# A change to a kernel

A Trainium2 kernel in raw Bass. Each change is traced through the code before it is run; then its result is given, and at the end why.

## The inputs

The reference program's inputs, by name, type and shape:

~~~text
x: float32 [64, 256, 256]
ctx_1024: float32 [64, 77, 256]
g_xattn: float32 [1]
g_ffn: float32 [1]
L0_xattn_Wq: float32 [256, 256]
L0_xattn_Wkv: float32 [256, 512]
L0_xattn_Wfc: float32 [256, 256]
L0_xattn_fc_b: float32 [256]
L0_xattn_qn_w: float32 [64]
L0_xattn_kn_w: float32 [64]
L0_ffn_Wr: float32 [8, 256]
L0_ffn_We: float32 [8, 256, 256]
~~~

## The kernel

This version passes the check below. Parts that the changes do not touch are left out, as marked.

~~~python
from contextlib import ExitStack
import concourse.bass as bass
from concourse import mybir
F32 = mybir.dt.float32
F32R = mybir.dt.float32r
BF16 = mybir.dt.bfloat16
ALU = mybir.AluOpType
ACT = mybir.ActivationFunctionType
AX = mybir.AxisListType
P = 128
B, LQ, D = 64, 256, 256
LK = 77
H, DH = 4, 64
E, TOPK = 8, 2
CAP = int(LQ * TOPK / E * 1.5) + 1
EPS = 1e-5
KC = D // P
BP = 2
PAIRS = B // BP
SUB = LQ // P
T = BP * SUB
# ... lines 22 to 24 left out
CTX_ROWS = B * LK
BLOCKS = -(-CTX_ROWS // P)
LOAD = 4
# ... lines 28 to 33 stand in the diff
def v_pieces():
    for h in range(H):
        row = h * LK
        while row < (h + 1) * LK:
# ... lines 38 to 41 left out
class Pair:
    def __init__(self, j, c):
        self.n = 2 * j + c
        self.half = j + c // 2
        self.parity = c % 2
class Signal:
    def __init__(self, sem, per_pair, unit=1):
        self.sem, self.per_pair, self.unit = sem, per_pair, unit
    def at(self, pair, k=None):
        return (pair.n * self.per_pair + (self.per_pair if k is None else k)) * self.unit
    def before(self, pair, back=1):
# ... lines 53 to 56 left out
def build(nc, x, ctx_in, g_xattn, g_ffn, Wq, Wkv, Wfc, fc_b, qn_w, kn_w, Wr, We, out):
    es = ExitStack()
    with es:
        def sb(name, shape, dt=F32):
            return es.enter_context(nc.sbuf_tensor(name, shape, dt))
        def bank(name):
            return es.enter_context(nc.psum_tensor(name, [P, 512], F32))
        def sem(name):
            return es.enter_context(nc.semaphore(name))
        def sig(name, per_pair, unit=1):
            return Signal(sem(name), per_pair, unit)
        x_v = x.rearrange("(n b) (q s) d -> n q b (s d)", b=BP, s=SUB)
# ... lines 69 to 77 stand in the diff
        first_weight = sb("first_weight", [P, E])
        minus_half = sb("minus_half", [P, 2 * 8])
        tanh_g = sb("tanh_g", [P, 2])
        bias_bc = sb("bias_bc", [P, D])
        bias_g = sb("bias_g", [P, D])
        qk_w = sb("qk_w", [P, 3])
        stage = sb("stage", [P, 2, E * D])
        stage_r = sb("stage_r", [P, KC, E])
        wq = sb("wq", [P, 2, KC, D], F32R)
        wkv = sb("wkv", [P, 2, KC, 2 * D], F32R)
        wfc = sb("wfc", [P, 2, KC, D], F32R)
        wr = sb("wr", [P, KC, 2, E], F32R)
        we = sb("we", [P, 2, KC, E * D], F32R)
        x_sb = sb("x_sb", [P, 2, T, D])
        ctx_sb = sb("ctx_sb", [P, CTX_HELD, D])
# ... lines 93 to 97 left out
        xn1 = sb("xn1", [P, T, D])
# ... lines 99 to 104 stand in the diff
        k_ve = sb("k_ve", [P, 2, H])
        k_r = sb("k_r", [P, 2, H])
        kn = k_sq
        kT_sb = sb("kT_sb", [P, 3, KC, P])
        kd = sb("kd", [P, BP, KC, 2, LK])
        v_nat = sb("v_nat", [P, V_HELD, 2, D], F32R)
# ... lines 111 to 140 left out
        both = sb("both", [P, T, E], BF16)
# ... lines 142 to 152 left out
        bkA, bkB, bkC, bkD, bkE, bkF = (bank(f"bk{c}") for c in "ABCDEF")
        bkM = [bank("bkM0"), bank("bkM1")]
        lgT_ps = bkC[0:2 * E, :]
        lg_ps = bkC[:, 0:T * 2 * E].rearrange("p (t a e) -> p t a e", a=2, e=E)
# ... lines 157 to 165 stand in the diff
        x2T_bank = [bkF, bkC]
        ROUTE_HALF, GAP_STEP, ROUTE_STEPS = 7, 9, 14
        w_in = sem("w_in")
        stage_in = [sem(f"stage_in{n}") for n in range(6)]
        stage_used = sem("stage_used")
        const_ready = sem("const_ready")
        tanh_ready = sem("tanh_ready")
        hi_ready = sem("hi_ready")
        setup_v = sem("setup_v")
# ... lines 175 to 180 stand in the diff
        rstd1_done = sig("rstd1_done", 1)
# ... lines 182 to 187 left out
        cT_ps, cT_hi, cT_lo = sem("cT_ps"), sem("cT_hi"), sem("cT_lo")
        kv_ps = sem("kv_ps")
        k_sq_done, k_ss_done, k_ve_done, k_r_done = sem("k_sq_done"), sem("k_ss_done"), sem("k_ve_done"), sem("k_r_done")
        kn_done = sem("kn_done")
        v_hi, v_lo = sem("v_hi"), sem("v_lo")
        kT_ps, kT_copied = sem("kT_ps"), sem("kT_copied")
        v_stored = [sem(f"v_stored{i}") for i in range(V_HELD)]
        kT_stored = [sem(f"kT_stored{i}") for i in range(K_HELD)]
# ... lines 196 to 214 left out
        pT_lo = sig("pT_lo", T)
# ... lines 216 to 245 left out
        weights = [
            (chunked(stage[:, 0, KC * D:3 * KC * D], 2 * D), Wkv.rearrange("(k p) f -> p k f", p=P), None, wkv),
            (chunked(stage[:, 0, 0:KC * D], D), Wq.rearrange("(k p) f -> p k f", p=P), None, wq),
            (chunked(stage[:, 0, 3 * KC * D:4 * KC * D], D), Wfc.rearrange("(k p) f -> p k f", p=P),
             tanh_g[:, 0:1], wfc),
            (stage_r[:], Wr.rearrange("e (k p) -> p k e", p=P), None,
# ... lines 252 to 254 left out
        FRONT_WEIGHTS = 4
        UNGATED = 2
        STAGE0_USERS = 3
        SLOTS = T * E // 2
        def block_rows(c):
# ... lines 260 to 269 stand in the diff
            return o_bank[b][:].rearrange("p (m q) -> p m q", m=KC)
# ... lines 271 to 274 left out
        def product(out, pairs):
            terms = [(l[a], r[b]) for l, r in pairs for a, b in SPLIT_TERMS]
            for i, (l, r) in enumerate(terms):
                mm = nc.tensor.matmul(out, l, r, start=(i == 0), stop=(i == len(terms) - 1))
            return mm
        ZEROS, BIAS_G, SETUP_V = 3, 4, 5
# ... lines 281 to 295 left out
        def _(sp):
            def load(pair):
                for used in (xb_done, xn1_done):
                    sp.wait_ge(used.sem, used.before(pair, 2))
                    sp.sem_inc(waits_alone, 1)
                sp.dma_start(x_sb[:, pair.parity].rearrange("p (b s) d -> p b (s d)", b=BP),
                             x_v[pair.n]).then_inc(x_in[pair.parity], 16)
            def load_weights(ns):
                for n in ns:
                    view, src = weights[n][0:2]
                    if n == len(weights) - 1:
                        sp.wait_ge(stage_used, STAGE0_USERS)
                    if src.shape[-1] == E:
                        with nc.allow_non_contiguous_dma("router weights, once"):
                            for k in range(KC):
                                sp.dma_start(view[:, k], src[:, k]).then_inc(stage_in[n], 16)
                    else:
                        sp.dma_start(view, src).then_inc(stage_in[n], 16)
            def load_ctx(g):
# ... lines 315 to 331 stand in the diff
                                 (bias_bc[:], fc_b.partition_broadcast(P)),
                                 (qk_w[0:DH, 0:1], qn_w.rearrange("(d o) -> d o", o=1)),
                                 (qk_w[DH:P, 0:1], qn_w.rearrange("(d o) -> d o", o=1)),
# ... lines 335 to 376 stand in the diff
                    h = slice(j * DH, (j + 1) * DH)
                    for m in range(KC):
                        sp.dma_start(kd[h, :, m, j], kT_of[f.n][h, :, m]).then_inc(kd_in.sem, 16)
            def put_v(f):
                sp.wait_ge(o_ps.sem, o_ps.before(f))
                sp.sem_inc(waits_alone, 1)
                for block, row, k, n, h in V_PIECES:
                    for a in range(2):
                        sp.dma_start(vf[row:row + n, a * BP:(a + 1) * BP, block, (h % 2) * DH:(h % 2 + 1) * DH].bitcast(F32),
                                     v_of[f.n][k:k + n, a, :, h * DH:(h + 1) * DH]).then_inc(v_put.sem, 16)
            def store(pair, b):
                for t in range(b * SUB, (b + 1) * SUB):
                    sp.wait_ge(y_done[t].sem, y_done[t].at(pair))
                    sp.sem_inc(waits_alone, 1)
                sp.dma_start(out_v[pair.n][:, b], y[:, b * SUB:(b + 1) * SUB].rearrange("p s d -> p (s d)")
                             ).then_inc(y_out[b].sem, 16)
# ... lines 393 to 411 stand in the diff
        @block.gpsimd
        def _(pool):
            pool.memset(ident[:], 0.0).then_inc(const_ready, 1)
# ... lines 415 to 428 left out
            def ln1(f):
                pool.wait_ge(var1_done.sem, var1_done.at(f))
                pool.wait_ge(xn1_done.sem, xn1_done.before(f))
                pow_m_half(rstd1[:], ve1[:], T, P).then_inc(rstd1_done.sem, 1)
            def make_xb(f, t):
                pool.wait_ge(setup_v, BIAS_G)
                pool.wait_ge(x1_done.sem, x1_done.before(f))
                nc.gpsimd.tensor_tensor(xb[:, t], x_sb[:, f.parity, t], bias_g[:], ALU.add
                                        ).then_inc(xb_done.sem, 1)
# ... lines 438 to 441 left out
            def k_rsqrt(c):
                rows, at = block_rows(c), c % 2
                pool.wait_ge(k_ss_done, c + 1)
                nc.gpsimd.tensor_scalar(k_ve[0:rows, at], k_ss[0:rows, at], 1.0 / DH, EPS, ALU.mult, ALU.add
                                        ).then_inc(k_ve_done, 1)
                pool.wait_ge(k_ve_done, c + 1)
# ... lines 448 to 458 stand in the diff
                pow_m_half(q_r[:].rearrange("p t h -> p (t h)")[:, half], q_ve[:, half], SUB * H, P
                           ).then_inc(q_r_done.sem, 1)
            def normalise(f, t):
                pool.wait_ge(p_inv_done.sem, p_inv_done.at(f, t + 1))
                pr = probs[:, t, 0:HK].rearrange("p (h k) -> p h k", k=LK)
                nc.gpsimd.tensor_tensor(pr, pr, p_inv[:, t].unsqueeze(2).to_broadcast([P, H, LK]), ALU.mult
                                        ).then_inc(probs_done.sem, 1)
# ... lines 466 to 480 left out
            def slots(m, p, f):
                if f:
                    ln1(f)
                if m:
# ... lines 485 to 490 stand in the diff
                    make_xb(f, 0)
                    q_rsqrt(f, 0)
                    q_rsqrt(f, 1)
                    make_xb(f, 1)
# ... lines 495 to 498 left out
                    normalise(f, 2)
                    normalise(f, 3)
                if m:
# ... lines 502 to 519 stand in the diff
                for t in range(T):
                    normalise(f, t)
# ... lines 522 to 528 left out
        def _(act):
            def gates():
                act.wait_ge(w_in, 16 * 7)
                nc.scalar.activation(tanh_g[:], tanh_g[:], ACT.Tanh).then_inc(tanh_ready, 1)
                act.wait_ge(tanh_ready, 1)
            def weights_hi(ns):
                for n in ns:
                    view, src, scale, w = weights[n]
                    act.wait_ge(stage_in[n], 16 * (KC if src.shape[-1] == E else 1))
                    if scale is None:
                        nc.scalar.activation(w[:, 0], view, ACT.Copy).then_inc(hi_ready, 1)
                    else:
                        nc.scalar.activation(w[:, 0], view, ACT.Copy, scale=scale).then_inc(hi_ready, 1)
            def copy(dst, src, **kw):
                return nc.scalar.activation(dst, src, ACT.Copy, **kw)
            def ln1(f):
                act.wait_ge(shift1_done.sem, shift1_done.at(f))
                act.wait_ge(xT_ps.sem, xT_ps.before(f))
                act.wait_ge(qT_ps.sem, qT_ps.before(f))
                for t in range(T):
                    nc.scalar.activation(xn1[:, t], x_sb[:, f.parity, t], ACT.Identity,
                                         scale=rstd1[:, t:t + 1], bias=shift1[:, t:t + 1]
                                         ).then_inc(xn1_done.sem, 1)
            def ln2(p):
                act.wait_ge(shift2_done.sem, shift2_done.at(p))
                act.wait_ge(x2T_ps.sem, x2T_ps.before(p))
                for t in range(T):
                    nc.scalar.activation(xn2[:, t], x1[:, p.parity, t], ACT.Identity,
                                         scale=rstd2[:, t:t + 1], bias=shift2[:, t:t + 1]
                                         ).then_inc(xn2_done.sem, 1)
            def ctx_hi(c):
                rows, at = block_rows(c), c % 2
                act.wait_ge(cT_ps, c + 1)
# ... lines 562 to 577 stand in the diff
                act.wait_ge(kT_ps, c + 1)
# ... lines 579 to 599 stand in the diff
                    if i >= 2:
# ... lines 601 to 610 stand in the diff
                copy(xT[:, 0, k], front_bank(f, k)[:]).then_inc(xT_hi.sem, 1)
# ... lines 612 to 653 left out
            def experts(m, c):
# ... lines 655 to 658 left out
                for i in range(2):
                    e = 2 * (c % (E // 2)) + i
                    ins = nc.scalar.activation(a_out[:, t % 2, (e // 4) * 2 + i],
                                               bkM[1][:, i * D:(i + 1) * D], ACT.Copy,
                                               scale=gate[:, m.parity, t, e:e + 1])
                ins.then_inc(a_ready.sem, 1)
            def chunk(k, m, p):
                pair, c = chunk_of(k, m, p)
                if pair:
                    experts(pair, c)
            def slot(k, m, p, f):
# ... lines 670 to 679 stand in the diff
                        xT_part(f, 0)
# ... lines 681 to 692 left out
                        q_part(f, 0)
# ... lines 694 to 699 stand in the diff
                        q_part(f, 1)
# ... lines 701 to 725 left out
                if k == 15:
                    chunk(k, m, p)
# ... lines 728 to 743 stand in the diff
                xT_part(g, 1)
# ... lines 745 to 754 stand in the diff
# ... lines 755 to 772 left out
        def _(dve):
# ... lines 774 to 776 left out
            def gated_constants():
                dve.wait_ge(tanh_ready, 1)
                nc.vector.tensor_scalar(bias_g[:], bias_bc[:], tanh_g[:, 0:1], None, ALU.mult
                                        ).then_inc(setup_v, 1)
                nc.vector.scalar_tensor_tensor(out=qk_w[:, 2:3], in0=qk_w[:, 0:1], scalar=float(DH) ** -0.5,
                                               in1=qk_w[:, 1:2], op0=ALU.mult, op1=ALU.mult
                                               ).then_inc(setup_v, 1)
            def weights_lo(ns):
                for n in ns:
                    view, _, scale, w = weights[n]
                    dve.wait_ge(hi_ready, n + 1)
                    if scale is None:
                        nc.vector.tensor_tensor(w[:, 1], view, w[:, 0].bitcast(F32), ALU.subtract
                                                ).then_inc(stage_used, 1)
                    else:
                        nc.vector.scalar_tensor_tensor(out=w[:, 1], in0=view, scalar=scale,
# ... lines 793 to 799 stand in the diff
                                               op0=ALU.mult, op1=ALU.subtract).then_inc(stage_used, 1)
            def lo(dst, src, hi):
                return nc.vector.tensor_tensor(dst, src, hi.bitcast(F32), ALU.subtract)
            def layernorm_stats(pair, src, stats, mv, ve, stats_done, var_done, tiles):
                for t in tiles:
                    nc.vector.bn_stats(stats[:, t], src[:, t]).then_inc(stats_done.sem, 1)
                for t in tiles:
                    dve.wait_ge(stats_done.sem, stats_done.at(pair, t + 1))
                    dve.sem_inc(waits_alone, 1)
# ... lines 809 to 812 left out
            def ln1(f):
                dve.wait_ge(x_in[f.parity], 16 * f.half + 16)
                dve.wait_ge(xn1_done.sem, xn1_done.before(f))
                layernorm_stats(f, x_sb[:, f.parity], stats1, mv1, ve1, stats1_done, var1_done, range(T))
# ... lines 817 to 819 left out
            def ln1_shift(f):
                dve.wait_ge(rstd1_done.sem, rstd1_done.at(f))
                shift(mv1, rstd1, shift1[:]).then_inc(shift1_done.sem, 1)
            def ln2_shift(p):
                dve.wait_ge(rstd2_done.sem, rstd2_done.at(p))
                shift(mv2, rstd2, shift2[:]).then_inc(shift2_done.sem, 1)
# ... lines 826 to 837 left out
            def ctx_lo(c):
# ... lines 839 to 845 stand in the diff
# ... lines 846 to 848 left out
                nc.vector.tensor_reduce(k_ss[0:rows, c % 2], k_sq[0:rows, c % 3].rearrange("k (h d) -> k h d", d=DH),
# ... lines 850 to 882 stand in the diff
# ... lines 883 to 904 left out
            def inverse(f, t):
                dve.wait_ge(exp_done.sem, exp_done.at(f, t + 1))
                nc.vector.reciprocal(p_inv[:, t], p_sum[:, t]).then_inc(p_inv_done.sem, 1)
# ... lines 908 to 999 left out
            def chunk(k, m, p):
                pair, c = chunk_of(k, m, p)
                if pair:
                    experts(pair, c)
            def slot(k, m, p, f):
                if k == 0:
                    if p:
                        o_part(p, 1)
# ... lines 1008 to 1013 stand in the diff
                    if f:
                        ln1_shift(f)
# ... lines 1016 to 1028 stand in the diff
                        q_mean(f, 0)
# ... lines 1030 to 1064 left out
                if k == 14:
# ... lines 1066 to 1071 left out
                    chunk(k, m, p)
# ... lines 1073 to 1094 stand in the diff
                xT_part(g, 1)
# ... lines 1096 to 1111 stand in the diff
                route(p, 0)
                inverse(f, 1)
# ... lines 1114 to 1130 left out
        def _(pe):
            pe.wait_ge(const_ready, 4 + E + 3)
            def moe(m, c):
# ... lines 1134 to 1142 left out
                product(bkM[c % 2][:], [
                    ([lhs[:, a, k, t * P:(t + 1) * P] for a in range(2)],
                     [we[:, a, k, ep * 512:(ep + 1) * 512] for a in range(2)]) for k in range(KC)]).then_inc(moe_ps.sem, 1)
            def fc(p, i):
                pe.wait_ge(o_lo.sem, o_lo.at(p, i + 1))
                for t in range(2 * i, 2 * i + 2):
                    mm = product(fc_bank[i][:, (t % 2) * D:(t % 2 + 1) * D], [
                        ([oT[:, a, m, t * P:(t + 1) * P] for a in range(2)],
# ... lines 1151 to 1174 stand in the diff
                rows = block_rows(c)
                pe.wait_ge(kn_done, c + 1)
# ... lines 1177 to 1196 stand in the diff
                if f.n != 1:
                    pe.wait_ge(x1_done.sem, x1_done.before(f))
                for k in range(KC):
                    for t in range(T):
                        tr = pe.transpose(front_bank(f, k)[:, t * P:(t + 1) * P], xn1[:, t, k * P:(k + 1) * P],
                                          ident[:])
                    tr.then_inc(xT_ps.sem, 1)
# ... lines 1204 to 1210 left out
            def q_transpose(f, i):
                pe.wait_ge(q_nat_done.sem, q_nat_done.at(f, i + 1))
                pe.wait_ge(q_sq_done.sem, q_sq_done.at(f, i + 1))
                for m in range(KC):
                    for j in range(SUB):
                        tr = pe.transpose(qT_half(f, i)[:, m, j * P:(j + 1) * P],
# ... lines 1217 to 1222 stand in the diff
                    mm = pe.matmul(s_bank[t][:, m * 2 * LK:(m + 1) * 2 * LK], qT[:, m, t * P:(t + 1) * P],
                                   kd[:, t // SUB, m].rearrange("p j k -> p (j k)"), start=True, stop=True)
                mm.then_inc(s_ps.sem, 1)
            def p_transpose(f, t):
                pe.wait_ge(probs_done.sem, probs_done.at(f, t + 1))
                for c in range(PC):
                    tr = pe.transpose(s_bank[t][:, c * P:(c + 1) * P], probs[:, t, c * P:(c + 1) * P], ident[:])
                tr.then_inc(pT_ps.sem, 1)
# ... lines 1231 to 1258 left out
            def logits_transpose(p):
# ... lines 1260 to 1264 left out
                tr.then_inc(lg_done.sem, 1)
            def positions(p):
# ... lines 1267 to 1270 left out
                pe.matmul(pos_ps[:, BP * E:], upto[:], mk[:, 0], start=True, stop=False)
                pe.matmul(pos_ps[:, BP * E:], before[:], mk[:, 1], start=False, stop=True).then_inc(pos_done.sem, 1)
            def slot(k, m, p, f):
# ... lines 1274 to 1282 stand in the diff
                    if f:
                        q(f, 0)
                    if p:
# ... lines 1286 to 1291 stand in the diff
                    if f:
# ... lines 1293 to 1315 left out
                    attend(f, 1, 0, p)
# ... lines 1317 to 1353 stand in the diff
                scores(f, 0)
# ... lines 1355 to 1389 left out
~~~

## The check

Each version is built for the chip and then run in the instruction-level simulator with its race detector on. The run must end, and the outputs must be finite and agree with the reference within bounds. A version can fail by a data race, a semaphore race, a deadlock, NaN or inf, wrong values, a read of memory that it has not written, or a refusal by the build. The simulator fills memory that was never written with NaN and refuses most reads of bytes that still belong to an earlier tile. The race detector takes semaphore waits and drains, with what follows from them, as order. Queue order serves between TensorE's matmuls and transposes, except in the row-tile case below; on another engine it does not order a compute instruction's write after an earlier compute instruction's read, whatever the distance. It also counts as data races, when nothing orders them, two engines on one PSUM bank and 32-partition quadrant, reads included; two matmuls from different row tiles of one tiling mode into one bank and quadrant; and two Pool instructions in which different Q7 cores both read or both write the same 16 partitions, the cores being counted from each operand's start partition. A wait on an engine's compute instruction covers its earlier compute instructions. Most reads of SBUF or PSUM bytes last written under another tensor's name are refused, padding included.

## Change 1, to the kernel above

~~~diff
--- before.py
+++ after.py
@@ -28,6 +28,7 @@
 V_HELD = 3
 K_HELD = 3
 CTX_HELD = 2 * LOAD
+FILL_BLOCKS = 13
 SPLIT_TERMS = ((0, 0), (0, 1), (1, 0))
 BIG = 3.0e38
 V_BLOCKS = ((0, 0), (1, 0), (1, 1), (2, 1))
@@ -69,9 +70,9 @@
         out_v = out.rearrange("(n b) (q s) d -> n q b (s d)", b=BP, s=SUB)
         ctx_rows = ctx_in.rearrange("b k d -> (b k) d")
         kT_d = nc.dram_tensor("kT_rows", (P, KC, CTX_ROWS), F32, kind="Internal").ap()
-        v_d = nc.dram_tensor("v_rows", (2, CTX_ROWS, D), F32, kind="Internal").ap()
+        v_d = nc.dram_tensor("v_rows", (CTX_ROWS, 2, D), F32, kind="Internal").ap()
         kT_of = kT_d.rearrange("p m (n b k) -> n p b m k", b=BP, k=LK)
-        v_of = v_d.rearrange("a (n b k) d -> n k a b d", b=BP, k=LK)
+        v_of = v_d.rearrange("(n b k) a d -> n k a b d", b=BP, k=LK)
         ident = sb("ident", [P, P])
         before = sb("before", [P, P], BF16)
         upto = sb("upto", [P, P], BF16)
@@ -99,6 +100,7 @@
         q_nat = xn1
         xb = sb("xb", [P, T, D])
         xT = sb("xT", [P, 2, KC, TOK], F32R)
+        ctx_late = sb("ctx_late", [P, 2, D])
         cT = sb("cT", [P, 2, 2, KC, P], F32R)
         k_sq = sb("k_sq", [P, 3, D])
         k_ss = sb("k_ss", [P, 2, H])
@@ -157,9 +159,7 @@
         pos_ps = bkC[:, T * 2 * E:T * 3 * E]
         front_banks = [bkA, bkB]
         front_banks_in_fill = [bkM[0], bkM[1]]
-        cT_bank = [bkA, bkB]
-        kT_bank = [bkF, bkC]
-        kv_bank = [bkD, bkE, bkM[0], bkM[1]]
+        kv_banks_in_fill = [bkD, bkE, bkM[0], bkM[1]]
         s_bank = [bkA, bkB, bkD, bkE]
         o_bank = [bkF, bkC]
         fc_bank = [bkA, bkB]
@@ -175,6 +175,7 @@
         waits_alone = sem("waits_alone")
         x_in = [sem("x_in0"), sem("x_in1")]
         ctx_in_sem = [sem("ctx_in0"), sem("ctx_in1")]
+        ctx_late_in = [sem("ctx_late_in0"), sem("ctx_late_in1")]
         y_out = [sig("y_out0", 1, 16), sig("y_out1", 1, 16)]
         stats1_done = sig("stats1_done", 4)
         var1_done = sig("var1_done", 5)
@@ -260,10 +261,33 @@
             return min(P, CTX_ROWS - c * P)
         def stored(c, held):
             return 16 * (c // held + 1)
-        HI_AT = {3: 1, 5: 2, 7: 3}
-        EXPERT_HI_AT = {10 + i: divmod(i, E // 2) for i in range(KC * (E // 2))}
-        LAST_WEIGHT_LOAD = 8
-        LN1_STATS, LN1_SHIFT, LN1_ROWS = 1, 3, 4
+        def in_fill(c):
+            return c < FILL_BLOCKS
+        def cT_psum(c):
+            cols = bkF[:, c % 2 * KC * P:(c % 2 + 1) * KC * P] if in_fill(c) else bkE[:, 0:KC * P]
+            return cols.rearrange("p (k r) -> p k r", k=KC)
+        def kT_psum(c):
+            cols = bkC[:, c % 2 * KC * P:(c % 2 + 1) * KC * P] if in_fill(c) else bkE[:, KC * P:2 * KC * P]
+            return cols.rearrange("p (m r) -> p m r", m=KC)
+        def kv_bank_of(c):
+            if not in_fill(c):
+                return 0
+            return 2 + c % 2 if c >= SCORE_BLOCK else c % 4
+        def kv_bank(c):
+            return kv_banks_in_fill[kv_bank_of(c)]
+        def kv_bank_user_before(c):
+            same = [b for b in range(c) if kv_bank_of(b) == kv_bank_of(c)]
+            return same[-1] if same else None
+        def ctx_rows_of(c):
+            return ctx_sb[:, c % CTX_HELD] if in_fill(c) else ctx_late[:, c % 2]
+        def block_of(f):
+            c = FILL_BLOCKS - 1 + f.n
+            return c if 1 <= f.n and c < BLOCKS else None
+        def last_block(f):
+            return ((f.n + 1) * BP * LK - 1) // P
+        SCORE_BLOCK = 10
+        HI_AT = {1: 1, 6: 2, 7: 3}
+        LN1_STATS, LN1_SHIFT, LN1_ROWS = 1, 2, 2
         def p_chunks(t):
             return s_bank[t][:, 0:PC * P].rearrange("p (c q) -> p c q", c=PC)
         def o_half(b):
@@ -315,17 +339,20 @@
                 if g > 1:
                     sp.wait_ge(cT_ps, (g - 1) * LOAD)
                     sp.sem_inc(waits_alone, 1)
-                n = min(LOAD, CTX_ROWS // P - g * LOAD)
+                n = min(LOAD, FILL_BLOCKS - g * LOAD)
                 at = g * LOAD % CTX_HELD
                 first_row = g * LOAD * P
                 sp.dma_start(ctx_sb[:, at:at + n],
                              ctx_rows[first_row:first_row + n * P].rearrange("(j p) d -> p j d", p=P)
                              ).then_inc(ctx_in_sem[g % 2], 16)
-                if (g + 1) * LOAD > CTX_ROWS // P and CTX_ROWS % P:
-                    sp.dma_start(ctx_sb[0:CTX_ROWS % P, at + n], ctx_rows[CTX_ROWS // P * P:]
-                                 ).then_inc(ctx_in_sem[g % 2], 16)
+            def load_late(c):
+                sp.wait_ge(cT_ps, c - 1)
+                sp.sem_inc(waits_alone, 1)
+                rows = block_rows(c)
+                sp.dma_start(ctx_late[0:rows, c % 2], ctx_rows[c * P:c * P + rows]).then_inc(ctx_late_in[c % 2], 16)
             load_weights([0])
             load_ctx(0)
+            load(Pair(0, 0))
             with nc.allow_non_contiguous_dma("small one-time loads"):
                 for dst, src in ((tanh_g[:, 0:1], g_xattn.partition_broadcast(P)),
                                  (tanh_g[:, 1:2], g_ffn.partition_broadcast(P)),
@@ -335,42 +362,30 @@
                                  (qk_w[0:DH, 1:2], kn_w.rearrange("(d o) -> d o", o=1)),
                                  (qk_w[DH:P, 1:2], kn_w.rearrange("(d o) -> d o", o=1))):
                     sp.dma_start(dst, src).then_inc(w_in, 16)
+            load_weights([1])
             load_ctx(1)
-            load(Pair(0, 0))
-            load_weights(range(1, FRONT_WEIGHTS + 1))
+            load_weights(range(UNGATED, FRONT_WEIGHTS))
             load(Pair(0, 1))
+            load_weights([FRONT_WEIGHTS])
             def store_v(c):
                 rows, at = block_rows(c), c % V_HELD
                 sp.wait_ge(v_lo, c + 1)
                 sp.sem_inc(waits_alone, 1)
-                for a in range(2):
-                    sp.dma_start(v_d[a, c * P:c * P + rows], v_nat[0:rows, at, a].bitcast(F32)
-                                 ).then_inc(v_stored[at], 16)
+                sp.dma_start(v_d[c * P:c * P + rows], v_nat[0:rows, at].bitcast(F32)).then_inc(v_stored[at], 16)
             def store_kT(c):
                 rows, at = block_rows(c), c % K_HELD
                 sp.wait_ge(kT_copied, c + 1)
                 sp.sem_inc(waits_alone, 1)
                 sp.dma_start(kT_d[:, :, c * P:c * P + rows], kT_sb[:, at, :, 0:rows]).then_inc(kT_stored[at], 16)
-            def all_stored():
-                sp.wait_ge(setup_v, ZEROS)
-                sp.sem_inc(waits_alone, 1)
-                for c in range(BLOCKS - V_HELD, BLOCKS):
-                    sp.wait_ge(v_stored[c % V_HELD], 2 * stored(c, V_HELD))
-                    sp.sem_inc(waits_alone, 1)
-                for c in range(BLOCKS - K_HELD, BLOCKS):
-                    sp.wait_ge(kT_stored[c % K_HELD], stored(c, K_HELD))
-                    sp.sem_inc(waits_alone, 1)
-            def contexts():
-                for i in range(BLOCKS + 2):
-                    if i < BLOCKS:
-                        store_v(i)
-                    if i >= 2:
-                        store_kT(i - 2)
-                    if i % LOAD == 0 and (i // LOAD + 2) * LOAD < BLOCKS:
-                        load_ctx(i // LOAD + 2)
-                    if i == LAST_WEIGHT_LOAD:
-                        load_weights([len(weights) - 1])
+            def stored_until(last):
+                for c in range(last - 2, last + 1):
+                    if c >= 0:
+                        sp.wait_ge(kT_stored[c % K_HELD], stored(c, K_HELD))
+                        sp.sem_inc(waits_alone, 1)
+                        sp.wait_ge(v_stored[c % V_HELD], stored(c, V_HELD))
+                        sp.sem_inc(waits_alone, 1)
             def put_k(f):
+                stored_until(last_block(f))
                 sp.wait_ge(s_ps.sem, s_ps.before(f))
                 sp.sem_inc(waits_alone, 1)
                 for j in range(2):
@@ -393,19 +408,38 @@
             def step(m, p, f, ahead):
                 if ahead:
                     load(ahead)
+                    if block_of(ahead):
+                        load_late(block_of(ahead))
                 if f:
                     put_k(f)
                     put_v(f)
                 store(m, 0)
+                if f and block_of(f):
+                    store_v(block_of(f))
+                    store_kT(block_of(f))
                 store(m, 1)
             def fill():
-                contexts()
-                all_stored()
-                put_k(Pair(0, 0))
-                put_v(Pair(0, 0))
+                for i in range(FILL_BLOCKS + 2):
+                    if i < FILL_BLOCKS:
+                        store_v(i)
+                    if i >= 2:
+                        store_kT(i - 2)
+                    if i % LOAD == 0 and (i // LOAD + 2) * LOAD < FILL_BLOCKS:
+                        load_ctx(i // LOAD + 2)
+                    if i == 6:
+                        sp.wait_ge(setup_v, ZEROS)
+                        sp.sem_inc(waits_alone, 1)
+                        put_k(Pair(0, 0))
+                        put_v(Pair(0, 0))
+                    if i == 9:
+                        load_weights([len(weights) - 1])
+                        load_late(block_of(Pair(0, 1)))
+                load_late(block_of(Pair(0, 2)))
                 load(Pair(0, 2))
                 put_k(Pair(0, 1))
                 put_v(Pair(0, 1))
+                store_v(block_of(Pair(0, 1)))
+                store_kT(block_of(Pair(0, 1)))
             pipeline(sp, fill, step)
             for b in range(BP):
                 sp.wait_ge(y_out[b].sem, 16 * PAIRS)
@@ -448,11 +482,6 @@
                 if c > 1:
                     pool.wait_ge(kn_done, c - 1)
                 pow_m_half(k_r[0:rows, at], k_ve[0:rows, at], H, rows).then_inc(k_r_done, 1)
-            def contexts():
-                for c in range(BLOCKS):
-                    k_rsqrt(c)
-                    if c == LN1_STATS:
-                        ln1(Pair(0, 0))
             def q_rsqrt(f, i):
                 pool.wait_ge(q_ve_done.sem, q_ve_done.at(f, i + 1))
                 half = slice(i * SUB * H, (i + 1) * SUB * H)
@@ -485,6 +514,8 @@
                     finish_tile(m, 0)
                 if p:
                     ln2(p)
+                if f and block_of(f):
+                    k_rsqrt(block_of(f))
                 if m:
                     finish_tile(m, 1)
                 if f:
@@ -502,18 +533,28 @@
                     finish_tile(m, 2)
                     finish_tile(m, 3)
             def first_round(f, g):
-                contexts()
-                make_xb(f, 0)
+                k_rsqrt(0)
+                k_rsqrt(1)
+                ln1(f)
+                k_rsqrt(2)
+                k_rsqrt(3)
+                q_rsqrt(f, 0)
+                k_rsqrt(4)
+                q_rsqrt(f, 1)
+                for c in range(5, SCORE_BLOCK):
+                    k_rsqrt(c)
                 ln1(g)
-                q_rsqrt(f, 0)
-                q_rsqrt(f, 1)
-                for t in (1, 3, 2):
+                for t in range(T):
+                    if SCORE_BLOCK + t < FILL_BLOCKS:
+                        k_rsqrt(SCORE_BLOCK + t)
+                    normalise(f, t)
+                for t in range(T):
                     make_xb(f, t)
-                for t in range(T):
-                    normalise(f, t)
             def second_round(p, f):
                 ln2(p)
                 q_rsqrt(f, 0)
+                if block_of(f):
+                    k_rsqrt(block_of(f))
                 q_rsqrt(f, 1)
                 for t in range(T):
                     make_xb(f, t)
@@ -562,16 +603,16 @@
                 if c > 1:
                     act.wait_ge(kv_ps, c - 1)
                 copy(cT[:, at, 0, :, 0:rows],
-                     cT_bank[at][:, 0:KC * P].rearrange("p (k r) -> p k r", k=KC)[:, :, 0:rows]).then_inc(cT_hi, 1)
+                     cT_psum(c)[:, :, 0:rows]).then_inc(cT_hi, 1)
             def kv(c):
                 rows = block_rows(c)
-                bank = kv_bank[c % 4][0:rows]
+                bank = kv_bank(c)[0:rows]
                 act.wait_ge(kv_ps, c + 1)
                 if c > 2:
                     act.wait_ge(kT_ps, c - 2)
                 nc.scalar.activation(k_sq[0:rows, c % 3], bank[:, 0:D], ACT.Square).then_inc(k_sq_done, 1)
                 if c >= V_HELD:
-                    act.wait_ge(v_stored[c % V_HELD], 2 * stored(c - V_HELD, V_HELD))
+                    act.wait_ge(v_stored[c % V_HELD], stored(c - V_HELD, V_HELD))
                 copy(v_nat[0:rows, c % V_HELD, 0], bank[:, D:2 * D]).then_inc(v_hi, 1)
             def kT_part(c):
                 rows = block_rows(c)
@@ -579,21 +620,13 @@
                 if c >= K_HELD:
                     act.wait_ge(kT_stored[c % K_HELD], stored(c - K_HELD, K_HELD))
                 copy(kT_sb[:, c % K_HELD, :, 0:rows],
-                     kT_bank[c % 2][:, 0:KC * P].rearrange("p (m r) -> p m r", m=KC)[:, :, 0:rows],
+                     kT_psum(c)[:, :, 0:rows],
                      scale=qk_w[:, 2:3]).then_inc(kT_copied, 1)
-            def expert_hi(k, ep):
-                act.wait_ge(stage_in[FRONT_WEIGHTS + k], 16)
-                pair = slice(ep * 2 * D, (ep + 1) * 2 * D)
-                nc.scalar.activation(we[:, 0, k, pair], stage[:, 1 - k, pair], ACT.Copy, scale=tanh_g[:, 1:2]
-                                     ).then_inc(hi_ready, 1)
-            def contexts():
-                ctx_hi(0)
-                weights_hi([0])
-                gates()
-                for i in range(BLOCKS + 2):
-                    if i + 1 < BLOCKS:
+            def contexts(blocks):
+                for i in blocks:
+                    if i + 1 < FILL_BLOCKS:
                         ctx_hi(i + 1)
-                    if i < BLOCKS:
+                    if i < FILL_BLOCKS:
                         kv(i)
                     if i == 2:
                         act.wait_ge(setup_v, SETUP_V)
@@ -601,10 +634,6 @@
                         kT_part(i - 2)
                     if i in HI_AT:
                         weights_hi([HI_AT[i]])
-                    if i in EXPERT_HI_AT:
-                        expert_hi(*EXPERT_HI_AT[i])
-                    if i == LN1_ROWS:
-                        ln1(Pair(0, 0))
             def xT_part(f, k):
                 act.wait_ge(xT_ps.sem, xT_ps.at(f, k + 1))
                 act.wait_ge(q_ps.sem, q_ps.before(f))
@@ -670,10 +699,14 @@
                 if k == 0 and p:
                     o_part(p, 1)
                 if k == 1:
+                    if f and block_of(f):
+                        ctx_hi(block_of(f))
                     chunk(k, m, p)
                 if k == 3:
                     if f:
                         ln1(f)
+                        if block_of(f):
+                            kv(block_of(f))
                     chunk(k, m, p)
                 if k == 4:
                     if f:
@@ -694,6 +727,8 @@
                 if k == 7:
                     if f:
                         q(f, 1)
+                        if block_of(f):
+                            kT_part(block_of(f))
                     chunk(k, m, p)
                 if k == 8:
                     if f:
@@ -728,16 +763,27 @@
                     if f:
                         o_part(f, 0)
             def first_round(f, g):
-                contexts()
+                ctx_hi(0)
+                weights_hi([0])
+                gates()
+                contexts(range(0, 2))
+                ln1(f)
+                contexts(range(2, 3))
                 xT_part(f, 0)
                 xT_part(f, 1)
+                contexts(range(3, 4))
                 q(f, 0)
+                contexts(range(4, 5))
                 q(f, 1)
                 q_part(f, 0)
+                contexts(range(5, 6))
                 q_part(f, 1)
+                contexts(range(6, SCORE_BLOCK))
                 ln1(g)
                 for t in range(T):
                     exps(f, t)
+                    contexts(range(SCORE_BLOCK + t, SCORE_BLOCK + t + 1))
+                contexts(range(SCORE_BLOCK + T, FILL_BLOCKS + 2))
                 for t in range(T):
                     pT_part(f, t)
                 xT_part(g, 0)
@@ -745,10 +791,17 @@
                 o_part(f, 0)
             def second_round(p, f):
                 o_part(p, 1)
+                if block_of(f):
+                    ctx_hi(block_of(f))
                 q(f, 0)
+                if block_of(f):
+                    kv(block_of(f))
+                weights_hi([FRONT_WEIGHTS, FRONT_WEIGHTS + 1])
                 q(f, 1)
                 q_part(f, 0)
                 ln2(p)
+                if block_of(f):
+                    kT_part(block_of(f))
                 q_part(f, 1)
                 x2T_part(p, 0)
                 x2T_part(p, 1)
@@ -793,7 +846,7 @@
                                                        in1=w[:, 0].bitcast(F32), op0=ALU.mult,
                                                        op1=ALU.subtract).then_inc(stage_used, 1)
             def expert_lo(k, ep):
-                dve.wait_ge(hi_ready, FRONT_WEIGHTS + k * (E // 2) + ep + 1)
+                dve.wait_ge(hi_ready, FRONT_WEIGHTS + k + 1)
                 pair = slice(ep * 2 * D, (ep + 1) * 2 * D)
                 nc.vector.scalar_tensor_tensor(out=we[:, 1, k, pair], in0=stage[:, 1 - k, pair],
                                                scalar=tanh_g[:, 1:2], in1=we[:, 0, k, pair].bitcast(F32),
@@ -839,7 +892,7 @@
                 rows, at = block_rows(c), c % 2
                 dve.wait_ge(cT_hi, c + 1)
                 lo(cT[:, at, 1, :, 0:rows],
-                   cT_bank[at][:, 0:KC * P].rearrange("p (k r) -> p k r", k=KC)[:, :, 0:rows], cT[:, at, 0, :, 0:rows]
+                   cT_psum(c)[:, :, 0:rows], cT[:, at, 0, :, 0:rows]
                    ).then_inc(cT_lo, 1)
             def kv(c):
                 rows = block_rows(c)
@@ -850,33 +903,24 @@
                                         AX.X, ALU.add).then_inc(k_ss_done, 1)
                 dve.wait_ge(v_hi, c + 1)
                 v = v_nat[0:rows, c % V_HELD]
-                lo(v[:, 1], kv_bank[c % 4][0:rows, D:2 * D], v[:, 0]).then_inc(v_lo, 1)
+                lo(v[:, 1], kv_bank(c)[0:rows, D:2 * D], v[:, 0]).then_inc(v_lo, 1)
             def k_scale(c):
                 rows = block_rows(c)
                 dve.wait_ge(k_r_done, c + 1)
                 nc.vector.tensor_tensor(
                     kn[0:rows, c % 3].rearrange("k (h d) -> k h d", d=DH),
-                    kv_bank[c % 4][0:rows, 0:D].rearrange("k (h d) -> k h d", d=DH),
+                    kv_bank(c)[0:rows, 0:D].rearrange("k (h d) -> k h d", d=DH),
                     k_r[0:rows, c % 2].unsqueeze(2).to_broadcast([rows, H, DH]), ALU.mult).then_inc(kn_done, 1)
-            def contexts():
-                weights_lo([0])
-                ctx_lo(0)
-                gated_constants()
-                for i in range(BLOCKS + 1):
-                    if i + 1 < BLOCKS:
+            def contexts(blocks):
+                for i in blocks:
+                    if i + 1 < FILL_BLOCKS:
                         ctx_lo(i + 1)
-                    if i >= 1:
+                    if 1 <= i < FILL_BLOCKS + 1:
                         k_scale(i - 1)
-                    if i < BLOCKS:
+                    if i < FILL_BLOCKS:
                         kv(i)
-                    if i - 1 in HI_AT:
-                        weights_lo([HI_AT[i - 1]])
-                    if i - 1 in EXPERT_HI_AT:
-                        expert_lo(*EXPERT_HI_AT[i - 1])
-                    if i == LN1_STATS:
-                        ln1(Pair(0, 0))
-                    if i == LN1_SHIFT:
-                        ln1_shift(Pair(0, 0))
+                    if i in HI_AT:
+                        weights_lo([HI_AT[i]])
             def xT_part(f, k):
                 dve.wait_ge(xT_hi.sem, xT_hi.at(f, k + 1))
                 lo(xT[:, 1, k], front_bank(f, k)[:], xT[:, 0, k]).then_inc(xT_lo.sem, 1)
@@ -1008,6 +1052,8 @@
                     chunk(k, m, p)
                     if f:
                         ln1(f)
+                if k == 1 and f and block_of(f):
+                    ctx_lo(block_of(f))
                 if k == 2:
                     if p:
                         residual(p, 0)
@@ -1016,13 +1062,18 @@
                     if p:
                         residual(p, 1)
                     chunk(k, m, p)
-                if k == 3 and p:
-                    ln2_shift(p)
+                if k == 3:
+                    if p:
+                        ln2_shift(p)
+                    if f and block_of(f):
+                        kv(block_of(f))
                 if k == 4:
                     if f:
                         xT_part(f, 0)
                         xT_part(f, 1)
                     chunk(k, m, p)
+                if k == 5 and f and block_of(f):
+                    k_scale(block_of(f))
                 if k == 6:
                     if f:
                         q_sums(f, 0)
@@ -1073,22 +1124,32 @@
                     if f:
                         o_part(f, 0)
             def first_round(f, g):
-                contexts()
+                weights_lo([0])
+                ctx_lo(0)
+                gated_constants()
+                contexts(range(0, 2))
+                ln1(f)
+                contexts(range(2, 3))
+                ln1_shift(f)
                 xT_part(f, 0)
                 xT_part(f, 1)
+                contexts(range(3, 4))
                 q_sums(f, 0)
                 q_mean(f, 0)
-                ln1(g)
+                contexts(range(4, 5))
                 q_sums(f, 1)
                 q_mean(f, 1)
+                contexts(range(5, SCORE_BLOCK))
+                ln1(g)
+                row_max(f, 0)
                 ln1_shift(g)
-                row_max(f, 0)
-                row_max(f, 1)
-                row_max(f, 2)
-                inverse(f, 0)
-                row_max(f, 3)
+                contexts(range(SCORE_BLOCK, SCORE_BLOCK + 1))
                 for t in range(1, T):
-                    inverse(f, t)
+                    row_max(f, t)
+                    contexts(range(SCORE_BLOCK + t, SCORE_BLOCK + t + 1))
+                    inverse(f, t - 1)
+                contexts(range(SCORE_BLOCK + T, FILL_BLOCKS + 1))
+                inverse(f, T - 1)
                 for t in range(T):
                     pT_part(f, t)
                 xT_part(g, 0)
@@ -1096,16 +1157,28 @@
                 o_part(f, 0)
             def second_round(p, f):
                 o_part(p, 1)
+                if block_of(f):
+                    ctx_lo(block_of(f))
                 q_sums(f, 0)
                 q_mean(f, 0)
+                if block_of(f):
+                    kv(block_of(f))
                 residual(p, 0)
                 residual(p, 1)
+                if block_of(f):
+                    k_scale(block_of(f))
                 q_sums(f, 1)
                 q_mean(f, 1)
                 ln2_shift(p)
-                row_max(f, 0)
+                for ep in range(E // 2):
+                    expert_lo(0, ep)
+                expert_lo(1, 0)
+                expert_lo(1, 1)
                 x2T_part(p, 0)
                 x2T_part(p, 1)
+                row_max(f, 0)
+                expert_lo(1, 2)
+                expert_lo(1, 3)
                 for t in range(1, T):
                     row_max(f, t)
                 inverse(f, 0)
@@ -1151,24 +1224,27 @@
                          [wfc[:, a, m] for a in range(2)]) for m in range(KC)])
                 mm.then_inc(fc_ps.sem, 1)
             def ctx_transpose(c):
-                rows, at = block_rows(c), c % 2
-                g = c // LOAD
-                if c % LOAD == 0:
-                    last = (g + 1) * LOAD > CTX_ROWS // P
-                    pe.wait_ge(ctx_in_sem[g % 2], 16 * (g // 2 + 1 + (1 if last and CTX_ROWS % P else 0)))
-                if c > 1:
-                    pe.wait_ge(cT_lo, c - 1)
+                rows = block_rows(c)
+                if in_fill(c):
+                    if c % LOAD == 0:
+                        pe.wait_ge(ctx_in_sem[c // LOAD % 2], 16 * (c // LOAD // 2 + 1))
+                    if c > 1:
+                        pe.wait_ge(cT_lo, c - 1)
+                else:
+                    pe.wait_ge(ctx_late_in[c % 2], 16 * ((c - FILL_BLOCKS) // 2 + 1))
+                    pe.wait_ge(pT_lo.sem, pT_lo.at(Pair(0, c - FILL_BLOCKS)))
                 for k in range(KC):
-                    tr = pe.transpose(cT_bank[at][:, k * P:k * P + rows], ctx_sb[0:rows, c % CTX_HELD, k * P:(k + 1) * P],
+                    tr = pe.transpose(cT_psum(c)[:, k, 0:rows], ctx_rows_of(c)[0:rows, k * P:(k + 1) * P],
                                       ident[0:rows, 0:rows])
                 tr.then_inc(cT_ps, 1)
             def kv(c):
                 rows, at = block_rows(c), c % 2
                 pe.wait_ge(cT_lo, c + 1)
-                if c > 3:
-                    pe.wait_ge(kn_done, c - 3)
-                    pe.wait_ge(v_lo, c - 3)
-                product(kv_bank[c % 4][0:rows, :], [
+                other = kv_bank_user_before(c)
+                if other is not None:
+                    pe.wait_ge(kn_done, other + 1)
+                    pe.wait_ge(v_lo, other + 1)
+                product(kv_bank(c)[0:rows, :], [
                     ([cT[:, at, a, k, 0:rows] for a in range(2)],
                      [wkv[:, a, k] for a in range(2)]) for k in range(KC)]).then_inc(kv_ps, 1)
             def k_transpose(c):
@@ -1177,20 +1253,16 @@
                 if c > 1:
                     pe.wait_ge(kT_copied, c - 1)
                 for m in range(KC):
-                    tr = pe.transpose(kT_bank[c % 2][:, m * P:m * P + rows], kn[0:rows, c % 3, m * P:(m + 1) * P],
+                    tr = pe.transpose(kT_psum(c)[:, m, 0:rows], kn[0:rows, c % 3, m * P:(m + 1) * P],
                                       ident[0:rows, 0:rows])
                 tr.then_inc(kT_ps, 1)
-            def contexts():
-                for _ in range(17):
-                    pe.matmul(bkF[:, 0:P], ident[:], ident[:], start=True, stop=True)
-                ctx_transpose(0)
-                pe.wait_ge(stage_used, 1)
-                for i in range(BLOCKS + 2):
-                    if i + 1 < BLOCKS:
+            def contexts(blocks):
+                for i in blocks:
+                    if i + 1 < FILL_BLOCKS:
                         ctx_transpose(i + 1)
-                    if i < BLOCKS:
+                    if i < FILL_BLOCKS:
                         kv(i)
-                    if i >= 2:
+                    if 2 <= i < FILL_BLOCKS + 2:
                         k_transpose(i - 2)
             def x_transpose(f):
                 pe.wait_ge(xn1_done.sem, xn1_done.at(f))
@@ -1217,6 +1289,10 @@
                                           q_nat[:, 2 * i + j, m * P:(m + 1) * P], ident[:])
                 tr.then_inc(qT_ps.sem, 1)
             def scores(f, t):
+                if t == 2 and block_of(f):
+                    pe.wait_ge(v_lo, block_of(f) + 1)
+                if t == 3 and block_of(f):
+                    pe.wait_ge(kT_copied, block_of(f) + 1)
                 pe.wait_ge(kd_in.sem, kd_in.at(f))
                 pe.wait_ge(qT_done.sem, qT_done.at(f, 1 if t == 0 else SUB))
                 for m in range(KC):
@@ -1274,9 +1350,13 @@
                 pair, c = chunk_of(k, m, p)
                 if pair:
                     moe(pair, c)
+                if k == 0 and f and block_of(f):
+                    ctx_transpose(block_of(f))
                 if k == 1 and p:
                     fc(p, 0)
                     fc(p, 1)
+                if k == 2 and f and block_of(f):
+                    kv(block_of(f))
                 if k == 3 and f:
                     x_transpose(f)
                 if k == 5:
@@ -1286,6 +1366,8 @@
                         x2_transpose(p, 0)
                         x2_transpose(p, 1)
                 if k == 6 and f:
+                    if block_of(f):
+                        k_transpose(block_of(f))
                     q_transpose(f, 0)
                     q(f, 1)
                 if k == 7:
@@ -1317,37 +1399,49 @@
                 if k == 15 and f:
                     attend(f, 0, 1, p)
                     attend(f, 1, 1, p)
-            def keep_busy(n):
-                for _ in range(n):
-                    pe.matmul(bkF[:], wkv[:, 0, 0, 0:P], wkv[:, 0, 0], start=True, stop=True)
             def first_round(f, g):
-                contexts()
+                for _ in range(17):
+                    pe.matmul(bkA[:, 0:P], ident[:], ident[:], start=True, stop=True)
+                ctx_transpose(0)
+                pe.wait_ge(stage_used, 1)
+                contexts(range(0, 3))
+                x_transpose(f)
+                contexts(range(3, 4))
                 pe.wait_ge(stage_used, UNGATED)
-                pe.wait_ge(setup_v, ZEROS)
-                x_transpose(f)
                 q(f, 0)
+                contexts(range(4, 5))
                 q(f, 1)
                 q_transpose(f, 0)
+                contexts(range(5, 6))
                 q_transpose(f, 1)
-                pe.wait_ge(kT_copied, BLOCKS)
-                keep_busy(6)
-                pe.wait_ge(v_lo, BLOCKS)
+                contexts(range(6, SCORE_BLOCK))
+                pe.wait_ge(kn_done, SCORE_BLOCK)
+                pe.wait_ge(v_lo, SCORE_BLOCK)
                 for t in range(T):
                     scores(f, t)
+                contexts(range(SCORE_BLOCK, FILL_BLOCKS + 2))
+                pe.wait_ge(v_lo, FILL_BLOCKS)
                 x_transpose(g)
-                for t in range(T):
-                    keep_busy(3)
+                pe.wait_ge(setup_v, ZEROS)
+                for t in range(T):
                     p_transpose(f, t)
+                pe.wait_ge(kT_copied, FILL_BLOCKS)
                 for b in range(BP):
                     attend(f, 0, b, None)
                     attend(f, 1, b, None)
+                if block_of(g):
+                    ctx_transpose(block_of(g))
             def second_round(p, f):
                 q(f, 0)
+                if block_of(f):
+                    kv(block_of(f))
                 pe.wait_ge(stage_used, FRONT_WEIGHTS)
                 fc(p, 0)
                 fc(p, 1)
                 q(f, 1)
                 q_transpose(f, 0)
+                if block_of(f):
+                    k_transpose(block_of(f))
                 q_transpose(f, 1)
                 x2_transpose(p, 0)
                 x2_transpose(p, 1)
~~~

### Trace

1. The hunks in order.
   - FILL_BLOCKS = 13 is added.
   - DRAM v_rows becomes (CTX_ROWS, 2, D), and v_of is re-viewed.
   - SBUF ctx_late [P, 2, D] is added.
   - The bank lists cT_bank, kT_bank and kv_bank go; helpers over bkF, bkC, bkD, bkE, bkM0, bkM1 replace them.
   - ctx_late_in[2] semaphores are added.
   - block_of, last_block, SCORE_BLOCK = 10 and a new HI_AT are added.
   - SP: load_ctx is cut to 13 blocks; load_late and stored_until are added; there is one v store per block; step and fill are rearranged.
   - Pool, ACT, DVE and PE: contexts is split into ranges inside first_round; one late block goes into each later round; expert weights move to second_round.
   - PE: scores gets v_lo and kT_copied waits, first_round gets new kn_done, v_lo and kT_copied waits, and keep_busy is dropped.

2. Constants. CTX_ROWS = 64*77 = 4928, BLOCKS = 39, and the last block has 64 rows. block_of gives 13 for n = 1 and 38 for n = 26, so blocks 0..12 fall in the fill and 13..38 later, each once. last_block is 1 for n = 0, 2 for n = 1, 31 for n = 25 and 38 for n = 31. By n = 25, blocks up to 36 are already stored, so supply stays ahead of use.

3. DRAM layout. The new v_of has axes n k a b d, as before. store_v writes rows [c*128, +rows] with both halves from `v_nat[0:rows, at]`, shape [rows, 2, 256] on both sides. The two counts per block become one, and the ACT wait drops its factor 2 accordingly. That agrees.

4. Does stored_until cover older blocks, and can DMAs c and c+3 share a semaphore in flight? ACT waits `kT_stored[c % K_HELD]` for block c-3 before it copies block c, and SP waits kT_copied before it stores c. The v side does the same through v_stored, v_hi and v_lo. So DMA c+3 starts only after DMA c has its full 16, which is the condition the Trainium skill's DMA page sets for sharing a semaphore. Older blocks follow by the same chain. Closed.

5. ctx loads. g = 0 and 1 go first. At i = 0, g = 2 waits cT_ps >= 4; at i = 4, g = 3 has n = min(4, 13-12) = 1, slot 4, and waits cT_ps >= 8. PE for block 12 waits ctx_in_sem[1] >= 16*(3//2+1) = 32, which is two loads on that semaphore. Correct. The stall at i = 4 ends when PE transposes block 7 in its i = 6; by then ACT needs only stores up to v block 2 and kT block 0 or 1, which SP issued by i = 3. No cycle there.

6. Weights. HI_AT {1:1, 6:2, 7:3}: ACT does wq hi at i = 1, wfc at 6 and wr at 7. hi_ready counts n+1 = 2, 3, 4, then 5 and 6 in second_round, and expert_lo waits 4+k+1 = 5 or 6. stage_used reaches 3 at DVE i = 6, before SP needs it at i = 9. These counts agree.

7. Banks in the fill. Blocks 0..9 use c % 4, so block 8 lies in bkD and block 9 in bkE; blocks 10, 11, 12 use bkM0, bkM1, bkM0. kv_bank_user_before(10) is 6 (6 % 4 = 2), 11 gives 7 and 12 gives 10. Scores use bkA, bkB, bkD and bkE. Scores 2 and 3 must therefore follow the last readers of blocks 8 and 9, which are DVE's k_scale and its v lo. PE carries `pe.wait_ge(kn_done, SCORE_BLOCK)` and `pe.wait_ge(v_lo, SCORE_BLOCK)` for this, both ahead of `scores(f, 0)`.

8. Who raises kn_done to 10? Only k_scale increments it, once per block: k_scale(0) makes 1, k_scale(8) makes 9, k_scale(9) makes 10. In DVE's contexts the line is `if 1 <= i < FILL_BLOCKS + 1: k_scale(i - 1)`, so k_scale lags i by one.
   - i = 0: no k_scale; kv(0).
   - i = 1: k_scale(0), kn_done = 1.
   - i = 5: k_scale(4), kn_done = 5.
   - i = 9, the last of range(5, 10): ctx_lo(10), k_scale(8), kv(9). kn_done = 9, v_lo = 10.
   - i = 10: k_scale(9), kn_done = 10.

9. Where does DVE's i = 10 stand? DVE's first_round reads `contexts(range(5, SCORE_BLOCK))`, `ln1(g)`, `row_max(f, 0)`, `ln1_shift(g)`, then `contexts(range(SCORE_BLOCK, SCORE_BLOCK + 1))`. So row_max(f, 0) stands before k_scale(9) on the same queue. row_max reduces the scores of tile 0 in s_bank[0] = bkA, which `scores(f, 0)` writes and signals through s_ps. Its body is among the lines left out, but the maximum of a PE result has to be ordered on DVE by a wait, here likely on that signal; without one it would race.

10. The PE side. After contexts(range(6, 10)), whose last trip is ctx_transpose(10), kv(9), k_transpose(7), PE stops at kn_done >= 10. k_transpose(7) needs only kn_done 8. PE holds kn_done at 9 and issues no score. DVE waits in row_max(f, 0) for s_ps, which stays 0. Each stands behind the other.

11. Could another engine break this? Pool has k_rsqrt(9) in range(5, SCORE_BLOCK), so k_r_done reaches 10, but k_scale is on DVE alone. ACT next waits at exps(f, 0), for row maxima or scores. SP goes on to its i = 9: store_v(9) passes with v_lo = 10, then load_late(13) waits cT_ps >= 12 while PE has transposed block 10 (cT_ps = 11), so SP stops too. ln1(g) depends on x_in[1], loaded early, and on xn1_done.before(g), from pair 0's ln1. Nothing raises kn_done. The loop is closed.

12. Did the old order avoid it? There, DVE's contexts ran to i = 39 with all k_scale done before any row_max, and PE waited kT_copied and v_lo for all blocks first. The new split gave PE a count one ahead of what DVE issues before row_max.

13. Remaining places, briefly. ctx_late is 2 KiB per partition, small growth. Late block 13: load_late waits cT_ps >= 12, and PE waits ctx_late_in[1] >= 16; block 14 waits slot 0 >= 16 and block 15 slot 1 >= 32, all in step. load_late(c) waits cT_ps >= c-1, meaning block c-2 was transposed, which frees the slot. Late cT and kT share bkE with their own column halves; scores(f, 2) and (f, 3) gain waits for v_lo and kT_copied. None of these is reached before the stall.

14. Weighing. The cycle PE (kn_done >= 10) to DVE (k_scale(9) behind row_max(f, 0)) to PE (scores(f, 0)) does not depend on timing and lies in the first round. No earlier race was found in the fill. The forecast is a deadlock in first_round, with kn_done stuck at 9.

Verdict before the run: it deadlocks (chance of passing: 4 in 100).

### Result

The version failed with a data race.

~~~text
PsumBankConflict: PSUM bank conflict (core 0): PE WRITE(bkF) and the earlier DVE READ(bkF) both use PSUM bank 5, partitions 0-31, and nothing orders them: the earlier instruction is DVE instruction #5 and engine PE is only synchronized with DVE instructions through #4.
Prior Instruction I-9268 : DVE TensorTensor wait:S[cT_hi]>=1 out=[dt.float32r@cT_set+256:[[1024, 128], [1, 256]]] in=[dt.float32@bkF_set:[[512, 128], [1, 256]], dt.float32@cT_set:[[1024, 128], [1, 256]]] op=AluOpType.subtract  update:S[cT_lo]++1
Current Instruction I-16545 :  PE Matmult wait:S[stage_used]>=1 out=[dt.float32@bkF_set+256:[[512, 128], [1, 128]]] in=[dt.float32@ident_set:[[128, 128], [1, 128]], dt.float32@ctx_sb_set+256:[[2048, 128], [1, 128]]] start_tensor_calc=True stop_tensor_calc=True is_transpose=True tile_size=(128, 128) tile_position=(0, 0) 
~~~

## Trying a fix

The message has PE, transposing block 1 into bkF+256, meet DVE's read of block 0 from bkF (DVE #5; PE synchronized only through #4). The new `cT_psum` packs both parities into one bank, but `ctx_transpose` still waits as for two banks: nothing for c = 1, later `cT_lo` at c - 1. The repair must wait for c. `kT_psum` repeats this in bkC, so `kT_copied` must reach c. Two hidden stalls need mending. ACT's `ln1(f)` precedes `ctx_hi(3)`, while DVE's `ctx_lo(3)` precedes `ln1_shift(f)`; ACT's block goes first. Steps 8 to 11 found the other: `k_scale(9)` must precede `row_max(f, 0)`. Moving all of DVE's i = 10 would fail, since `ctx_lo(11)` needs PE past the scores; only `k_scale(9)` moves.

~~~diff
--- before.py
+++ after.py
@@ -768,6 +768,6 @@
                 gates()
                 contexts(range(0, 2))
+                contexts(range(2, 3))
                 ln1(f)
-                contexts(range(2, 3))
                 xT_part(f, 0)
                 xT_part(f, 1)
@@ -916,5 +916,5 @@
                     if i + 1 < FILL_BLOCKS:
                         ctx_lo(i + 1)
-                    if 1 <= i < FILL_BLOCKS + 1:
+                    if 1 <= i < FILL_BLOCKS + 1 and i != SCORE_BLOCK:
                         k_scale(i - 1)
                     if i < FILL_BLOCKS:
@@ -1141,4 +1141,5 @@
                 q_mean(f, 1)
                 contexts(range(5, SCORE_BLOCK))
+                k_scale(SCORE_BLOCK - 1)
                 ln1(g)
                 row_max(f, 0)
@@ -1229,6 +1230,6 @@
                     if c % LOAD == 0:
                         pe.wait_ge(ctx_in_sem[c // LOAD % 2], 16 * (c // LOAD // 2 + 1))
-                    if c > 1:
-                        pe.wait_ge(cT_lo, c - 1)
+                    if c > 0:
+                        pe.wait_ge(cT_lo, c)
                 else:
                     pe.wait_ge(ctx_late_in[c % 2], 16 * ((c - FILL_BLOCKS) // 2 + 1))
@@ -1251,6 +1252,6 @@
                 rows = block_rows(c)
                 pe.wait_ge(kn_done, c + 1)
-                if c > 1:
-                    pe.wait_ge(kT_copied, c - 1)
+                if c > 0:
+                    pe.wait_ge(kT_copied, c)
                 for m in range(KC):
                     tr = pe.transpose(kT_psum(c)[:, m, 0:rows], kn[0:rows, c % 3, m * P:(m + 1) * P],
~~~

Each transpose now follows the last reader of the preceding block in its bank. The added counts come from DVE or ACT work one trip earlier, so they should close no cycle. `k_scale(9)` runs once, after Pool can supply `k_r_done` 10, and `kn_done` reaches 10 before the scores. The main risk is a further fault in the later rounds, where late blocks share bkD and bkE and several front-bank lines are left out. Passing is more likely than not. Chance of passing: 70 in 100.

The patched version passed the check.

The run confirms the patch as a whole under the check, not on a chip; no hunk was tested alone, so neither stall is proven by a run. It cures the race by ordering the readers of both shared banks. It gives up PE's overlap with ACT and DVE on the preceding block's reads. The `ln1` stall could also be mended on DVE, by putting `ln1_shift(f)` before `contexts(range(2, 3))`.

## Why change 1 failed

The deciding rule is the check's, also on the Trainium skill's PSUM page: access counts by bank and 32-partition quadrant, whatever the columns. Before the change `cT_bank = [bkA, bkB]` and `kT_bank = [bkF, bkC]` alternated, so waits two blocks behind were enough. A chip would be harmed when the two overlap: `PSUM_COLLISION` and wrong data in the read.

The trace in hindsight. Step 7 went wrong by omission. It counted the kv and score banks of the fill and skipped `cT_psum` and `kT_psum`, although step 1 listed their new banks. Step 14 then stated "No earlier race was found in the fill". Trying `if c > 1:` with c = 1 against `ctx_lo(0)` would have shown the race. Step 13 looked only at the late sharing of bkE.

The counts of steps 8 to 11 recount correctly, and the cycle through `row_max(f, 0)` is likely but not certain, since its body is not printed. Step 11 put ACT in the wrong place for that stall: ACT would stop in `ln1(g)`, before `exps(f, 0)`, because DVE's `ln1_shift(g)` stands behind `row_max(f, 0)`. That leaves the cycle as it is. Step 14 was still wrong to forecast `kn_done` stuck at 9. Without the race, the `ln1` cycle comes first: DVE would stop in `ctx_lo(3)`, at the head of trip i = 2, with `kn_done` at 1, because ACT waits for `shift1_done` before it reaches `ctx_hi(3)`. No step compared those two queues. Neither stall was run, because the race comes at the second context transpose.

To carry over. When buffers that alternated between PSUM banks are packed as halves of one bank, check every wait that runs two blocks behind: in each quadrant that both touch, the write of block c must be ordered against the other engines' reads of block c-1. Here the write is placed after them. Try the first trip where the wait is skipped.
